# A change to a kernel

A Trainium2 kernel in raw Bass. Each change is traced through the code before it is run; then its result is given, and at the end why.

## The inputs

From the reference program:

~~~python
kernel_name = 'mk_seq_preln_d1_jaxref_r4_7b0c52'
~~~

The reference program's inputs, by name, type and shape:

~~~text
L0_attn_x: float32 [2, 2048, 256]
L0_attn_Wq: float32 [256, 256]
L0_attn_Wk: float32 [256, 256]
L0_attn_Wv: float32 [256, 256]
L0_attn_Wb: float32 [256, 4]
L0_attn_conv_q: float32 [256, 1, 4]
L0_attn_conv_k: float32 [256, 1, 4]
L0_attn_conv_v: float32 [256, 1, 4]
L0_attn_g: float32 [64]
L0_attn_Wo: float32 [256, 256]
L0_ffn_centroids: float32 [8, 256]
L0_ffn_routing_bias: float32 [8]
L0_ffn_Wfc_r: float32 [8, 1024, 256]
L0_ffn_Wproj_r: float32 [8, 256, 1024]
L0_ffn_Wfc_sh: float32 [2, 1024, 256]
L0_ffn_Wproj_sh: float32 [2, 256, 1024]
~~~

## The kernel

This version passes the check below. Parts that the changes do not touch are left out, as marked.

~~~python
from contextlib import ExitStack
import numpy as np
import concourse.bass as bass
from concourse import mybir
ALU = mybir.AluOpType
ACT = mybir.ActivationFunctionType
F32 = mybir.dt.float32
F16 = mybir.dt.float16
I32 = mybir.dt.int32
AX_X = mybir.AxisListType.X
P = 128
BATCH, SEQ, D = 2, 2048, 256
TOK = BATCH * SEQ
NH, HD = 4, 64
CH = 64
TAPS = 4
EPS = 1e-5
DB = D // P
GRP = 512
GT = GRP // P
GROUPS = TOK // GRP
ROUNDS = GROUPS // BATCH
GCH = GRP // CH
LEVELS = 6
FF = 1024
FB = FF // P
N_SH, N_RT, TOPK = 2, 8, 2
SLOTS = N_SH + N_RT
PIECE = 1024
PIECES = 2 * DB * FF // PIECE
SH_PIECES = N_SH * PIECES
# ... lines 32 to 38 left out
XT = 256
SLOTS_A = 16
XB = XT // P
X_TILES = TOK // XT
TTOK = TOK // P
FULL_TILES = TOK * TOPK // XT
PAIR_TILES = N_RT * P // XT
R_TILES = FULL_TILES + PAIR_TILES
IDX_COLS = R_TILES * XB
# ... lines 48 to 52 left out
FED = 7
FED_ROWS = [row_tile(n, 0) for n in range(FED)]
REST_ROWS = [row_tile(n, 1) for n in range(FED)] + [row_tile(n, h) for n in range(FED, GROUPS) for h in range(GRP // XT)]
EARLY = 5
FINAL = len(REST_ROWS) - EARLY
G_EARLY, G_ROUTED = FED, FED + EARLY
G_FINAL = G_ROUTED + R_TILES
U_EARLY, U_ROUTED = N_SH * FED, N_SH * (FED + EARLY)
U_FINAL = U_ROUTED + R_TILES
PEELED = 8
L_TILES = R_TILES + N_SH * FINAL
# ... lines 64 to 78 left out
class Ring:
    def __init__(self, banks, fills, sem_full, sem_empty):
        self.banks, self.fills = banks, fills
        self.at = {name: i for i, (name, _) in enumerate(fills)}
        self.sem_full, self.sem_empty = sem_full, sem_empty
        self.count = {e: sum(o == e for _, o in fills) for e in sem_empty}
# ... lines 85 to 87 left out
    def full(self, n, name):
        return self.sem_full, n * len(self.fills) + self.at[name] + 1
# ... lines 90 to 123 left out
class Tile:
    def __init__(self, g, rows=None, k=None, half=None):
        self.g, self.rows, self.k, self.half = g, rows, k, half
# ... lines 127 to 133 left out
    def par(self):
        return self.k if self.half is not None else self.g % 2
    @property
    def turn(self):
# ... lines 138 to 144 stand in the diff
        if self.g < G_ROUTED:
            return N_SH * self.g + e
        return N_SH * (self.g - G_FINAL) + U_FINAL + e
    def unit_par(self, e=0):
# ... lines 149 to 158 left out
def routed_tile(i):
    return Tile(G_ROUTED + i)
def looped_tile(k, j):
    g = G_ROUTED + j
    return Tile(2 * k + g, None, g % 2, k + g // 2)
def final_tile(v):
    return Tile(G_FINAL + v, REST_ROWS[EARLY + v])
def late_units(eng, turn, up, down, between=None, spare=None, looped=L_TILES):
# ... lines 167 to 185 left out
    pairs = (looped - 2 - PEELED) // 2
    with eng.Fori(PEELED // 2, PEELED // 2 + pairs) as k:
        for j in range(2):
            up(looped_tile(k, j + 1), 0)
            turn(looped_tile(k, j + 2))
# ... lines 191 to 206 stand in the diff
            own = ((back, t - 2, GROUPS), (tail, t - 3, GROUPS), (front, t - 1, GROUPS), (ahead, t, GROUPS))
            fed = ((down, t - 5, FED), (up, t - 4, FED))
            for stage, n, last in (fed + own if lead else own + fed):
                if stage and 0 <= n < last:
# ... lines 211 to 214 left out
def build(nc, x, w_proj, conv_w, g_col, w_o, cent, bias, w_ffn,
          ident, lvl_masks, eye2, head_sel, head_ones, block_tri, row_iota, tile_iota, pref, lane_iota, col_iota, tok_base, part_iota, out):
    ctx = ExitStack()
    with ctx:
        def sb(name, shape, dt=F32):
            return ctx.enter_context(nc.sbuf_tensor(name, shape, dt))
        def sem(name):
            return ctx.enter_context(nc.semaphore(name))
# ... lines 223 to 229 stand in the diff
        arena_used = [0]
        def early(*shape):
            n = int(np.prod(shape))
            assert arena_used[0] + n <= N_RT * PIECES * PIECE, (arena_used, n)
# ... lines 234 to 243 left out
        def carve(room, start, shape, dt=F32):
            n = int(np.prod(shape)) // (2 if dt == F16 else 1)
            a = room[:, start:start + n]
            a = a.bitcast(dt) if dt != F32 else a
            if len(shape) > 1:
                names = "abcd"[:len(shape)]
                a = a.rearrange(f"p ({' '.join(names)}) -> p {' '.join(names)}",
                                **{k: z for k, z in zip(names[1:], shape[1:])})
            return a, start + n
        late = 0
        xg, bt, yo, xs, hs = [], [], [], [], []
        for tiles, shape, dt in ((xg, (XB, D), F32), (bt, (XB, D), F32), (yo, (XB, D), F32),
                                 (xs, (2, DB, XT), F16), (hs, (2, FB, XT), F16)):
            for _ in range(2):
                tile, late = carve(late_room[:], late, shape, dt)
                tiles.append(tile)
# ... lines 260 to 271 stand in the diff
                            ("used", (N_RT,)), ("half", (N_RT,)), ("start", (N_RT,)), ("shift", (N_RT,)),
                            ("ends", (2 * N_RT,)), ("first", (1,))):
            scr[name], at = carve(arena, at, shape)
        scr["cmp"], _ = carve(arena, at, (N_RT, X_TILES))
        for name, shape in (("laneh", (TTOK, P)), ("colh", (2, TTOK, IDX_COLS))):
            scr[name], at = carve(arena, at, shape, F16)
# ... lines 278 to 303 stand in the diff
        kr_room = early(GT * D)
        Kr = kr_room.rearrange("p (d t) -> p d t", d=DB)
        xn = kr_room.rearrange("p (k d) -> p k d", k=GT)
# ... lines 307 to 316 left out
        for rooms, shape in ((X, (GT, P)), (QT, (DB, GRP)), (VT, (DB, GRP)), (KT, (DB, GRP)), (Kt, (GT, D)), (th, (DB, GRP))):
# ... lines 318 to 328 left out
        xl, _ = carve(late_room[:], 0, (GT, D))
# ... lines 330 to 360 left out
        ps = ctx.enter_context(nc.psum_tensor("ps", [P, 8, 512], F32))
# ... lines 362 to 421 left out
        gelu_done = sem("gelu_done")
        h_high = sem("h_high")
        h_low = sem("h_low")
# ... lines 425 to 430 stand in the diff
        scored = sem("scored")
        route = sem("route")
        mask_ready = sem("mask_ready")
# ... lines 434 to 436 left out
        routed = sem("routed")
        lanes_hot = sem("lanes_hot")
        cols_hot = sem("cols_hot")
# ... lines 440 to 451 stand in the diff
                  {"act": sem("front_act"), "dve": sem("front_dve")})
        bk = Ring([ps[:, b, :] for b in (2, 3)], BACK_FILLS, sem("back_full"),
                  {"act": sem("back_act"), "dve": sem("back_dve")})
# ... lines 455 to 457 left out
        rank_bank = ps[:, 7, :]
# ... lines 459 to 467 left out
        def rows_of(ap, t):
            return ap[bass.ds(t * XT, XT), :].rearrange("(k p) d -> p k d", p=P)
# ... lines 470 to 484 left out
        def settled(eng, s, value):
            eng.wait_ge(s, value)
            eng.sem_inc(passed, 1)
        block = ctx.enter_context(nc.Block())
        @block.sync
        def _(sp):
            def load_ahead(n):
                if n:
                    sp.wait_ge(xn_ready, GT * n)
                sp.dma_start(xl, tokens(x, n)).then_inc(xl_in[n % BATCH], 16)
            def load_shared_piece(p):
                if p >= 2:
                    sp.wait_ge(w_split, p - 1)
                sp.dma_start(wstage[:, p % 2, :], w_ffn[p:p + 1].rearrange("a p n -> p (a n)")).then_inc(w_in[p % 2], 16)
            load_ahead(0)
            for dst, src in ((wp_stage, w_proj), (cw, conv_w), (idt[:], ident), (masks, lvl_masks),
                             (minus2i, eye2), (wo, w_o), (gcol, g_col), (cen, cent), (headsel, head_sel),
                             (headones, head_ones)):
                sp.dma_start(dst, src).then_inc(const_in, 16)
# ... lines 504 to 510 left out
            def load_base(t):
                if t.g >= 2:
                    before = t.g - 2 if t.g < G_FINAL + 2 else None
                    if t.g < G_ROUTED:
                        sp.wait_ge(y_out, N_SH * before + 1)
                    elif before is not None:
                        sp.wait_ge(y_out, U_ROUTED)
                    else:
                        sp.wait_ge(y_out, t.unit() - N_SH * 2 + 1)
                sp.dma_start(bt[t.par], rows_of(base_d, t.rows)).then_inc(base_in[t.par], 16)
            def load_tile(t):
                if t.turn >= 2:
                    sp.wait_ge(x_turned, t.turn - 1)
                sp.dma_start(xg[t.par], rows_of(x2n_d, t.rows)).then_inc(x_loaded[t.par], 16)
            def store_acc(t):
                sp.wait_ge(y_out, t.unit(N_SH - 1) + 1)
                sp.dma_start(rows_of(acc_d, t.rows), yo[t.par]).then_inc(y_stored[t.par], 16)
            def load_piece(p):
                if p >= 2:
                    sp.wait_ge(rw_low, p - 1)
                else:
                    sp.wait_ge(w_split, SH_PIECES)
                src = w_ffn[SH_PIECES + p:SH_PIECES + p + 1].rearrange("a p n -> p (a n)")
                sp.dma_start(wstage[:, p % 2, :], src).then_inc(rw_in[p % 2], 16)
            PIECES_AT = {(6, 0): range(0, 4), (6, 1): range(4, 7), (6, 2): range(7, 8), (6, 3): range(8, 9),
                         (7, 0): range(9, 12), (7, 1): range(12, 15), (7, 2): range(15, 16)}
            for n in range(GROUPS):
                b = n % BATCH
                if n:
                    sp.wait_ge(tokens_out[1 - b], 32 * ((n + 1) // 2))
                sp.dma_start(xr, tokens(x, n)).then_inc(xr_in[b], 16)
                if n == GROUPS - 1:
                    sp.wait_ge(xn_ready, GT * GROUPS)
                    load_tile(early_tile(0))
                    load_tile(early_tile(1))
                    sp.wait_ge(*bk.full(GROUPS - 1, f"Z{LEVELS - 1}"))
                    for dst, src in ((scr["rc"], block_tri), (scr["prefc"], pref), (scr["biasc"], bias),
                                     (scr["kc"], row_iota), (scr["tc"], tile_iota), (scr["lanec"], lane_iota),
                                     (scr["colc"], col_iota), (scr["tilec"], tok_base), (scr["partc"], part_iota)):
                        sp.dma_start(dst, src).then_inc(route_in, 16)
# ... lines 551 to 558 left out
                sp.wait_ge(x2n_ready, GT * (n + 1))
                sp.dma_start(tokens(x2n_d, n), x2n).then_inc(tokens_out[b], 16)
# ... lines 561 to 564 left out
                sp.wait_ge(base_ready, n + 1)
                sp.dma_start(tokens(base_d, n), xr).then_inc(tokens_out[b], 16)
                for p in PIECES_AT.get((n, 3), ()):
                    load_piece(p)
            for b in range(BATCH):
                sp.wait_ge(tokens_out[b], 32 * ROUNDS)
# ... lines 571 to 580 left out
            for v in range(EARLY):
                if v + 2 < EARLY:
                    load_tile(early_tile(v + 2))
                for e in range(N_SH):
                    load_before(N_SH * v + e)
# ... lines 586 to 632 stand in the diff
            pool.memset(minus_half, -0.5).then_inc(consts_made, 1)
            for b in range(BATCH):
                pool.memset(hist[b], 0.0).then_inc(consts_made, 1)
                pool.memset(Sd[b], 0.0).then_inc(consts_made, 1)
# ... lines 637 to 655 left out
            def tail(slot, n, b):
# ... lines 657 to 659 left out
                if slot == 3:
                    pool.wait_ge(q_sq, DB * (n + 1))
                    pool.wait_ge(o_own_sq, DB * (n + 1))
                    pool.tensor_tensor(osqT, osqT, qsqT, ALU.add).then_inc(o_sq, 1)
# ... lines 664 to 669 left out
                if slot == 12:
                    pool.wait_ge(x2n_ready, GT * n + GT)
                    pool.tensor_tensor(xr, xr, x2n, ALU.add).then_inc(base_ready, 1)
# ... lines 673 to 677 left out
            def gather(t, c, rows):
                pool.indirect_dma_start(
                    out=xg[t.par][:, c], out_offset=None, in_=x2n_d,
                    in_offset=bass.IndirectOffsetOnAxis(ap=rows, axis=0)).then_inc(x_gathered[t.par], 16)
            def gather_static(i):
                t = routed_tile(i)
# ... lines 684 to 696 stand in the diff
                pool.tensor_tensor(hot, hot, scr["tilec"].unsqueeze(2).to_broadcast([P, TTOK, IDX_COLS]),
                                   ALU.mult).then_inc(cols_hot, 1)
# ... lines 699 to 733 stand in the diff
            act.wait_ge(const_in, CONSTS_IN)
            for a in range(DB):
                act.activation(wp[:, 0, a], wp_stage[:, a], ACT.Copy, scale=W_SCALE).then_inc(wp_high, 1)
            def put(ring, n, name, dst):
                act.wait_ge(*ring.full(n, name))
                act.copy(dst, ring.bank(name)).then_inc(ring.empty(n, name)[0], 1)
            def front(slot, n, b):
                def silu(m):
                    i = CONV_ORDER.index(m)
                    act.wait_ge(conv_step, 3 * DB * (TAPS - 1) * n + (TAPS - 1) * (i + 1))
                    at = conv_at(m, b)
                    act.activation(at, at, ACT.Silu).then_inc(silu_done, 1)
                    if m in (2, 3):
                        act.wait_ge(silu_done, 3 * DB * n + i + 1)
                        act.activation(sqK[:, m - DB], at, ACT.Square).then_inc(squares, 1)
# ... lines 749 to 816 left out
            def tail(slot, n, b):
# ... lines 818 to 840 left out
                if slot == 14 and n < FED:
                    act.wait_ge(*tl.empty(n, f"x2nT{DB - 1}"))
                    if n >= 2:
                        act.wait_ge(up_done, 4 * N_SH * (n - 1))
                    act.activation(xs[n % 2][:, 0], x2nT[:, :, 0:XT], ACT.Copy, scale=X_SCALE).then_inc(fed_high, 1)
# ... lines 846 to 894 left out
            def extras(slot, t):
# ... lines 896 to 898 left out
                if (slot, t) == ROUTER_AT:
                    act.wait_ge(kept, 1)
                    act.wait_ge(route_in, 16 * ROUTE_IN)
                    act.activation(scr["sc"], logits[:], ACT.Sigmoid).then_inc(scored, 1)
                    act.wait_ge(route, 1)
                    act.activation(scr["bl"], scr["z"], ACT.Sigmoid).then_inc(scored, 1)
            run_attention(front, back, tail, ahead, up=up_piece, extra=extras)
            def x_high_half(t):
                act.wait_ge(x_turned, t.turn + 1)
                act.wait_ge(up_done, 4 * (t.unit() - (1 if t.routed else N_SH)))
                act.activation(xs[t.par][:, 0].rearrange("p d t -> p (d t)"), turn_bank, ACT.Copy,
                               scale=X_SCALE).then_inc(x_high, 1)
            def unit(n, b):
                gelu(n, 0)
                act.wait_ge(down_done, n - 1)
                for c in range(1, 4):
                    gelu(n, c)
                    high(n, b, c - 1)
                high(n, b, 3)
# ... lines 918 to 930 left out
        def _(pe):
# ... lines 932 to 951 left out
            def head_sums(dst, src):
                for k in range(GT):
                    for d in range(DB):
                        at = k * NH + d * (P // HD)
# ... lines 956 to 1025 left out
            def tail(slot, n, b):
# ... lines 1027 to 1033 left out
                if slot == 1:
# ... lines 1035 to 1037 left out
                    for d in range(DB):
                        own = qk[:, d].rearrange("p c t -> p (c t)") if b else qk[:, d, :, 0]
# ... lines 1040 to 1187 left out
        def _(dve):
# ... lines 1189 to 1213 left out
            def front(slot, n, b):
                def convolve(m):
                    i = CONV_ORDER.index(m)
                    at = 3 * DB * (TAPS - 1) * n + (TAPS - 1) * i
# ... lines 1218 to 1220 left out
                    for t in range(TAPS - 1):
                        if t:
                            dve.wait_ge(conv_step, at + t)
                        dve.scalar_tensor_tensor(conv_at(m, b), pre[:, m, t:t + GRP], cw[:, m, t:t + 1],
                                                 conv_at(m, b), ALU.mult, ALU.add).then_inc(conv_step, 1)
# ... lines 1226 to 1242 left out
                if slot == 8:
                    dve.wait_ge(*fr.empty(n, f"proj{PROJ - 1}"))
                    dve.wait_ge(*fr.empty(n, f"KT{DB - 1}"))
                    dve.scalar_tensor_tensor(KbT, th[b], 1.0, KT[b], ALU.add, ALU.mult).then_inc(kb_ready, 1)
                    dve.wait_ge(silu_done, 3 * DB * n + 2 * DB)
                    dve.scalar_tensor_tensor(vE[b][:, :, 0:b + 1], edge(th[b], b), 1.0, edge(VT[b], b),
                                             ALU.add, ALU.mult).then_inc(edges_kept, 1)
                    dve.wait_ge(kb_ready, n + 1)
                    dve.tensor_copy(kE[b][:, :, 0:b + 1], edge(KbT, b)).then_inc(edges_kept, 1)
                if slot == 9:
# ... lines 1253 to 1256 left out
                    dve.tensor_tensor(XTr, XTr, idt[:].unsqueeze(1).to_broadcast([P, GT, P]), ALU.add).then_inc(x0t_ready, 1)
# ... lines 1258 to 1263 left out
            def back(slot, n, b):
                if slot < 10 and slot % 2:
                    s = slot // 2 + 1
                    dve.wait_ge(*bk.full(n, f"Z{s}"))
                    dve.tensor_tensor(flat(X[b]), flat(X[b]), bk.bank(f"Z{s}"), ALU.add).then_inc(bk.empty(n, f"Z{s}")[0], 1)
                    if s == LEVELS - 1:
                        dve.wait_ge(*bk.empty(n, f"Z{s}"))
                        dve.scalar_tensor_tensor(X[b], X[b], 3.0, minus2i.unsqueeze(1).to_broadcast([P, GT, P]),
                                                 ALU.mult, ALU.add).then_inc(tt_ready, 1)
            def tail(slot, n, b):
# ... lines 1274 to 1276 left out
                if slot == 0:
# ... lines 1278 to 1286 left out
                    for d in range(DB):
# ... lines 1288 to 1291 left out
                        dve.scalar_tensor_tensor(ZB[:, d], th[b][:, d], 1.0, tl.bank(name),
                                                 ALU.add, ALU.mult).then_inc(tl.empty(n, name)[0], 1)
# ... lines 1294 to 1297 left out
                if slot == 2:
# ... lines 1299 to 1301 left out
                    dve.tensor_reduce(PR.rearrange("p a d c -> p (a d c)"),
                                      prod.rearrange("p a d (c t) -> p (a d c) t", t=CH), AX_X, ALU.add).then_inc(chunk_sums, 1)
                    dve.wait_ge(chunk_sums, n + 1)
                    dve.tensor_scalar(PR[:, 0], PR[:, 0], -0.5, 1.0, ALU.mult, ALU.add).then_inc(one_minus, 1)
# ... lines 1306 to 1308 left out
                    for d in range(DB):
                        dve.tensor_tensor_scan(Sd[b][:, d, 1:GCH + 1], PR[:, 0, d], PR[:, 1, d], Sd[b][:, d, 0:1],
                                               ALU.mult, ALU.add).then_inc(scanned, 1)
                    dve.wait_ge(scanned, DB * (n + 1))
                    before = Sd[b][:, :, 0:GCH].unsqueeze(3)
                    at = 8 * it + (3 if b else 0)
                    dve.tensor_tensor(chunks(oT), chunks(QT[b]), before.to_broadcast([P, DB, GCH, CH]), ALU.mult).then_inc(edge_u, 1)
                    own = wu[:, :, :, 0:e]
                    four = lambda a: a[:, :, 0:e].rearrange("p (d c) t -> p d c t", d=DB)
                    dve.tensor_tensor(own, four(kE[b]), before.to_broadcast([P, DB, GCH, e]), ALU.mult).then_inc(edge_u, 1)
                    dve.wait_ge(edge_u, at + 2)
                    dve.tensor_tensor(own, four(vE[b]), own, ALU.subtract).then_inc(edge_u, 1)
                    dve.wait_ge(edge_u, at + 3)
                    dve.wait_ge(*tl.full(n, "corr"))
                    w = 1 if b == 0 else BATCH + 1
                    sums = tl.bank("corr")[:, 0:GCH * w].rearrange("p (c t) -> p c t", t=w).unsqueeze(1)
                    if b:
                        dve.tensor_tensor(cross.unsqueeze(3), own[:, :, :, 0:1], sums[:, :, :, 2:3].to_broadcast([P, DB, GCH, 1]),
                                          ALU.mult).then_inc(edge_u, 1)
                        dve.wait_ge(edge_u, at + 4)
                        flat_own = wu.rearrange("p d c t -> p (d c) t")[:, :, 1:2]
                        dve.scalar_tensor_tensor(flat_own, cross.rearrange("p d c -> p (d c)").unsqueeze(2), -1.5, flat_own,
                                                 ALU.mult, ALU.add).then_inc(edge_u, 1)
                        dve.wait_ge(edge_u, at + 5)
# ... lines 1333 to 1335 left out
                    dve.wait_ge(edge_u, at + (5 if b else 3))
                    dve.scalar_tensor_tensor(edge(oT, b), wu.rearrange("p d c t -> p (d c) t")[:, :, 0:e], 0.5, edge(oT, b),
                                             ALU.mult, ALU.add).then_inc(o_ready, 1)
# ... lines 1339 to 1345 left out
                if slot == 8:
                    dve.wait_ge(xr_in[b], 16 * (it + 1))
                    for h in range(2):
# ... lines 1349 to 1351 left out
                        dve.tensor_tensor(part, part, tl.bank(name), ALU.add).then_inc(tl.empty(n, name)[0], 1)
# ... lines 1353 to 1358 left out
                if slot == 14:
                    dve.wait_ge(*tl.full(n, "logits"))
                    at = b * (TTOK // BATCH) + GT * it
                    dve.tensor_copy(logits[:, at:at + GT, :],
                                    tl.bank("logits")[:, 0:GT * N_RT].rearrange("p (k e) -> p k e", e=N_RT)).then_inc(tl.empty(n, "logits")[0], 1)
# ... lines 1364 to 1382 left out
                dve.scalar_tensor_tensor(lo, up_bank(n, c), H_SCALE, hi, ALU.mult, ALU.subtract).then_inc(h_low, 1)
            def y_shared(t, e):
                n, b = t.unit(e), t.unit_par(e)
# ... lines 1386 to 1392 stand in the diff
                flat = lambda a: a.rearrange("p k d -> p (k d)")
                dve.scalar_tensor_tensor(flat(yo[t.par]), down_bank(b), 1.0 / (H_SCALE * W_SCALE),
                                         flat(bt[t.par] if e == 0 else yo[t.par]), ALU.mult, ALU.add).then_inc(y_out, 1)
# ... lines 1396 to 1410 left out
            def then(ins, s=route):
                step[0] += 1
                ins.then_inc(route, 1)
                dve.wait_ge(route, step[0])
# ... lines 1415 to 1420 left out
                then(dve.tensor_tensor(r["tmp"], r["bl"], over_experts(r["m"]), ALU.is_equal))
                then(dve.tensor_tensor(r["tmp"], r["tmp"], over_tiles(r["prefc"]), ALU.mult))
                then(dve.tensor_reduce(r["mx"], r["tmp"], AX_X, ALU.max))
                then(dve.tensor_tensor(hot, r["tmp"], over_experts(r["mx"]), ALU.is_equal))
            rank = rank_bank[:, 0:TTOK * N_RT].rearrange("p (t e) -> p t e", e=N_RT)
            count = rank_bank[:, TTOK * N_RT:2 * TTOK * N_RT].rearrange("p (t e) -> p t e", e=N_RT)
            def router(part):
                if part == 0:
# ... lines 1429 to 1437 left out
                    dve.tensor_tensor(r["mask"], r["oh1"], r["oh2"], ALU.add).then_inc(mask_ready, 1)
                if part == 1:
# ... lines 1440 to 1447 left out
                    then(dve.tensor_tensor(r["half"], r["inc"][:, TTOK - 1, :], r["used"], ALU.is_gt))
# ... lines 1449 to 1462 left out
                    then(dve.tensor_tensor(r["pos"], r["pos"], over_tiles(r["start"]), ALU.add))
                    then(dve.tensor_tensor(r["over"], r["over"], over_tiles(r["shift"]), ALU.mult))
                    then(dve.tensor_tensor(r["pos"], r["pos"], r["over"], ALU.add))
# ... lines 1466 to 1477 stand in the diff
                    if c:
# ... lines 1479 to 1485 stand in the diff
                                          r["lanec"].unsqueeze(1).to_broadcast([P, LANE_TILES, P]),
                                          r["lanef"][:, c, tiles].unsqueeze(2).to_broadcast([P, LANE_TILES, P]),
                                          ALU.is_equal).then_inc(lanes_hot, 1)
                if part == 5:
                    units = r["tc"].unsqueeze(2).to_broadcast([P, IDX_COLS, 2 * N_RT])
                    ends = r["ends"].unsqueeze(1).to_broadcast([P, IDX_COLS, 2 * N_RT])
                    then(dve.tensor_tensor(r["cmpt"], ends, units, ALU.is_le))
# ... lines 1493 to 1496 left out
                    dve.tensor_scalar(eid[:, 0:IDX_COLS], r["es"], float(PIECES), float(SH_PIECES), ALU.mult, ALU.add).then_inc(routed, 1)
                    for e in range(N_SH):
                        own = eid[:, IDX_COLS:XB * L_TILES].rearrange("p (v e c) -> p v e c", e=N_SH, c=XB)[:, :, e]
                        dve.tensor_scalar(own, r["tc"][:, 0:XB * FINAL].rearrange("p (v c) -> p v c", c=XB), 0.0, float(e * PIECES),
                                          ALU.mult, ALU.add).then_inc(routed, 1)
# ... lines 1502 to 1508 stand in the diff
                    dve.tensor_tensor(score_diff[:], r["s12"][:, 0], r["s12"][:, 1], ALU.subtract).then_inc(picked, 1)
            def split_low(p):
                dve.wait_ge(rw_high, p + 1)
# ... lines 1512 to 1527 left out
                    low(n, b, c)
            def split(k):
                if k == 0:
# ... lines 1531 to 1550 stand in the diff
                    y_shared(t, e)
                    return
                if isinstance(t.g, int) and t.i >= R_TILES:
                    v, e = divmod(t.i - R_TILES, N_SH)
                    y_shared(final_tile(v), e)
                    if e == 0:
# ... lines 1557 to 1570 stand in the diff
                for part in ROUTER_STEPS.get(k, ()):
                    router(part)
            late_units(dve, x_low_half, unit_of, y_of, between=between, spare=split, looped=R_TILES)
def constants():
# ... lines 1575 to 1584 left out
    before = np.stack([(i[:, None] < i[None, :]), np.ones((P, P))], axis=1).astype(np.float32)
    def row(a):
        return np.ascontiguousarray(np.broadcast_to(np.asarray(a, np.float32), (P, len(a))))
    return {
        "ident": eye, "lvl_masks": masks, "eye2": -2.0 * eye, "head_sel": (i[:, None] // HD == np.arange(P // HD)).astype(np.float32), "head_ones": heads, "block_tri": before,
# ... lines 1590 to 1596 stand in the diff
        return np.ascontiguousarray(np.asarray(w).reshape(-1, P, w.shape[-1]).transpose(1, 0, 2))
    conv = np.concatenate([i[f"L0_attn_conv_{c}"].reshape(D, TAPS) for c in "qkv"])
    up = np.concatenate([i["L0_ffn_Wfc_sh"], i["L0_ffn_Wfc_r"]]).transpose(0, 2, 1)
    down = np.concatenate([i["L0_ffn_Wproj_sh"], i["L0_ffn_Wproj_r"]]).transpose(0, 2, 1)
# ... lines 1601 to 1626 left out
~~~

## The check

Each version is built for the chip and then run in the instruction-level simulator with its race detector on. The run must end, and the outputs must be finite and agree with the reference within bounds. A version can fail by a data race, a semaphore race, a deadlock, NaN or inf, wrong values, a read of memory that it has not written, or a refusal by the build. The simulator fills memory that was never written with NaN and refuses most reads of bytes that still belong to an earlier tile.

## Change 1, to the kernel above

~~~diff
--- before.py
+++ after.py
@@ -138,7 +138,10 @@
         return self.g - G_EARLY
     @property
     def stores(self):
-        return self.half if self.half is not None else self.g // 2
+        return self.g // 2 if self.g < G_ROUTED else (G_ROUTED + self.g - G_FINAL) // 2
+    @property
+    def scatters(self):
+        return self.half - G_ROUTED // 2 if self.half is not None else self.i // 2
     def unit(self, e=0):
         if self.routed:
             return self.g + (U_ROUTED - G_ROUTED)
@@ -191,16 +194,13 @@
             down(looped_tile(k, j), 0)
     for k in range(base + PEELED + 2 * pairs, len(units)):
         step(k)
-ACCS, YROWS = 6, 8
-PER_FINAL = XB * G_ROUTED // FINAL
-ACC_TILES = [XB * r + c for r in FED_ROWS + REST_ROWS[:EARLY] for c in range(XB)]
-COMBOS = []
+ACC_ROWS = FED_ROWS + REST_ROWS[:EARLY]
+PER_FINAL = G_ROUTED // FINAL
+assert PER_FINAL * FINAL == G_ROUTED and G_ROUTED % 2 == 0 and R_TILES % 2 == 0
+Y_ROWS = []
 for _v in range(FINAL):
-    COMBOS += [("acc", PER_FINAL * _v + q) for q in range(PER_FINAL)]
-    COMBOS += [("own", _v, c) for c in range(XB)]
-assert len(COMBOS) == TTOK
-def token_tile(combo):
-    return ACC_TILES[combo[1]] if combo[0] == "acc" else XB * REST_ROWS[EARLY + combo[1]] + combo[2]
+    Y_ROWS += ACC_ROWS[PER_FINAL * _v:PER_FINAL * (_v + 1)] + [REST_ROWS[EARLY + _v]]
+SCATTER_LAG = 4
 def run_attention(front, back, tail, ahead, down=None, up=None, extra=None, lead=False):
     for t in range(GROUPS + 4):
         for slot in range(SLOTS_A):
@@ -223,7 +223,7 @@
         base_d = nc.dram_tensor("base_d", (TOK, D), F32).ap()
         x2n_d = nc.dram_tensor("x2n_d", (TOK, D), F32).ap()
         acc_d = nc.dram_tensor("acc_d", (TOK, D), F32).ap()
-        ys_d = nc.dram_tensor("ys_d", (R_TILES * XT, D), F32).ap()
+        yt_d = nc.dram_tensor("yt_d", (TOK * TOPK + IDX_COLS * P, D), F32).ap()
         W = sb("W", [P, SLOTS * PIECES, 2, PIECE], F16)
         arena = W[:, N_SH * PIECES:, :, :].rearrange("p a b c -> p (a b c)").bitcast(F32)
         late_room = sb("late_room", [P, 8192])
@@ -260,12 +260,15 @@
         assert late <= 8192
         at = TABLE_ROOM
         scr = {}
-        for name, shape in (("lanef", (TOPK, TTOK)), ("colf", (TOPK, TTOK)), ("partrow", (IDX_COLS,)),
-                            ("s12", (2, TTOK)), ("p12", (2, TTOK))):
+        for name in ("pos_i", "lane"):
+            scr[name], at = carve(arena, at, (TOPK, TTOK), I32)
+        for name, shape in (("lanef", (TOPK, TTOK)), ("colf", (TOPK, TTOK)), ("s12", (2, TTOK))):
             scr[name], at = carve(arena, at, shape)
         picks = [(name, (TTOK, N_RT)) for name in ("z", "bl", "mask", "inc", "pos", "over")]
-        scr["cmpt"], _ = carve(arena, at, (IDX_COLS, 2 * N_RT))
-        assert IDX_COLS * 2 * N_RT <= len(picks) * TTOK * N_RT
+        scr["cmpt"], beside = carve(arena, at, (IDX_COLS, 2 * N_RT))
+        for name in ("partrow", "second", "empty", "token", "dump"):
+            scr[name], beside = carve(arena, beside, (IDX_COLS,))
+        assert beside - at <= len(picks) * TTOK * N_RT
         for name, shape in (*picks, ("onec", (TTOK,)),
                             ("oh1", (TTOK, N_RT)), ("oh2", (TTOK, N_RT)), ("tmp", (TTOK, N_RT)),
                             ("m", (TTOK,)), ("mx", (TTOK,)), ("nb", (N_RT,)), ("tb", (N_RT,)),
@@ -278,26 +281,26 @@
         assert at <= CONST_ROOM
         at = CONST_ROOM
         for name, shape in (("rc", (2, P)), ("prefc", (N_RT,)), ("biasc", (N_RT,)), ("kc", (X_TILES,)), ("tc", (IDX_COLS,)),
-                            ("lanec", (P,)), ("colc", (IDX_COLS,)), ("tilec", (TTOK,)), ("partc", (1,)),
+                            ("lanec", (P,)), ("colc", (IDX_COLS,)), ("tilec", (TTOK,)), ("partc", (TOPK + 1,)),
                             ("sc", (TTOK, N_RT)), ("es", (IDX_COLS,)), ("behind", (IDX_COLS,))):
             scr[name], at = carve(arena, at, shape)
         assert at <= N_RT * PIECES * PIECE
         score_diff = sb("score_diff", [P, TTOK])
         eid = sb("eid", [P, XB * L_TILES], I32)
-        pos_i = sb("pos_i", [P, 2, TTOK], I32)
-        lane = sb("lane", [P, 2, TTOK], I32)
-        col = sb("col", [P, 2, TTOK], I32)
         wtop = sb("wtop", [P, 2, TTOK])
         idx = sb("idx", [P, IDX_COLS], I32)
+        dst = sb("dst", [P, IDX_COLS], I32)
         gath = sb("gath", [P, 2, XB], I32)
+        scat = sb("scat", [P, 2, XB], I32)
         at = 0
-        acc, yrow = [], []
-        for _ in range(ACCS):
-            tile, at = carve(arena, at, (D,))
+        acc, yt = [], []
+        for _ in ACC_ROWS:
+            tile, at = carve(arena, at, (XB, D))
             acc.append(tile)
-        for _ in range(YROWS):
-            tile, at = carve(arena, at, (TOPK, D))
-            yrow.append(tile)
+        for _ in Y_ROWS:
+            tile, at = carve(arena, at, (XB, TOPK, D))
+            yt.append(tile)
+        assert at <= N_RT * PIECES * PIECE
         pre = early(3 * DB, GRP + TAPS - 1)
         wp = early(DB * PROJ * P).bitcast(F16).rearrange("p (a d m) -> p a d m", a=2, d=DB)
         xnT = early(DB * GRP).bitcast(F16).rearrange("p (a d t) -> p a d t", a=2, d=DB)
@@ -425,6 +428,7 @@
         down_done = sem("down_done")
         y_out = sem("y_out")
         y_stored = [sem(f"y_stored{b}") for b in range(2)]
+        y_scattered = [sem(f"y_scattered{b}") for b in range(2)]
         rw_in = [sem(f"rw_in{b}") for b in range(2)]
         rw_high = sem("rw_high")
         rw_low = sem("rw_low")
@@ -440,12 +444,13 @@
         cols_tagged = sem("cols_tagged")
         table_done = sem("table_done")
         idx_ready = sem("idx_ready")
+        dst_ready = sem("dst_ready")
         x_gathered = [sem(f"x_gathered{b}") for b in range(2)]
         gath_copied = sem("gath_copied")
-        acc_in = [sem(f"acc_in{b}") for b in range(ACCS)]
-        y_in = [sem(f"y_in{b}") for b in range(YROWS)]
+        acc_in = [sem(f"acc_in{b}") for b in range(len(ACC_ROWS))]
+        y_in = [sem(f"y_in{b}") for b in range(len(Y_ROWS))]
         combined = sem("combined")
-        acc_out = [sem(f"acc_out{b}") for b in range(ACCS)]
+        acc_out = sem("acc_out")
         kept = sem("kept")
         passed = sem("passed")
         fr = Ring([ps[:, b, :] for b in (0, 1)], FRONT_FILLS, sem("front_full"),
@@ -586,47 +591,33 @@
                 if v + 2 < EARLY:
                     load_base(early_tile(v + 2))
                 store_acc(early_tile(v))
-            def store_routed(t):
-                sp.wait_ge(y_out, t.unit() + 1)
-                dst = ys_d[bass.ds(t.i * XT, XT), :].rearrange("(k p) d -> p k d", p=P)
-                sp.dma_start(dst, yo[t.par]).then_inc(y_stored[t.par], 16)
-            for i in range(PEELED):
-                store_routed(routed_tile(i))
-            pairs = (R_TILES - 2 - PEELED) // 2
-            with sp.Fori(PEELED // 2, PEELED // 2 + pairs) as k:
-                for j in range(2):
-                    store_routed(looped_tile(k, j))
-            for i in range(PEELED + 2 * pairs, R_TILES):
-                left = R_TILES - 1 - i
-                if left < 2:
-                    load_base(final_tile(1 - left))
-                store_routed(routed_tile(i))
-            def load_acc(a):
-                if a >= ACCS:
-                    sp.wait_ge(acc_out[a % ACCS], 16 * (a // ACCS))
-                sp.dma_start(acc[a % ACCS], acc_d[ACC_TILES[a] * P:(ACC_TILES[a] + 1) * P, :]).then_inc(acc_in[a % ACCS], 16)
+            for v in range(2):
+                load_base(final_tile(v))
+            def load_sums(v):
+                for q in range(PER_FINAL + 1):
+                    at = (PER_FINAL + 1) * v + q
+                    if q < PER_FINAL:
+                        sp.dma_start(acc[PER_FINAL * v + q], rows_of(acc_d, Y_ROWS[at])).then_inc(acc_in[PER_FINAL * v + q], 16)
+                    src = yt_d[TOPK * XT * Y_ROWS[at]:TOPK * XT * (Y_ROWS[at] + 1), :].rearrange("(k p c) d -> p k c d", p=P, c=TOPK)
+                    sp.dma_start(yt[at], src).then_inc(y_in[at], 16)
+            def store_sums(at, sums, done):
+                sp.wait_ge(combined, XB * TOPK * (at + 1))
+                sp.dma_start(rows_of(out, Y_ROWS[at]), sums).then_inc(done, 16)
             for b in range(2):
-                sp.wait_ge(y_stored[b], 16 * sum(g % 2 == b for g in range(G_ROUTED)))
-            for a in range(ACCS):
-                load_acc(a)
+                sp.wait_ge(y_stored[b], 16 * (G_ROUTED // 2))
+                sp.wait_ge(y_scattered[b], 16 * XB * (R_TILES // 2))
+            load_sums(0)
             for v in range(FINAL):
+                if v + 1 < FINAL:
+                    load_sums(v + 1)
                 for q in range(PER_FINAL):
-                    a = PER_FINAL * v + q
-                    sp.wait_ge(combined, TOPK * (COMBOS.index(("acc", a)) + 1))
-                    sp.dma_start(out[ACC_TILES[a] * P:(ACC_TILES[a] + 1) * P, :], acc[a % ACCS]).then_inc(acc_out[a % ACCS], 16)
-                    if q and a - 1 + ACCS < len(ACC_TILES):
-                        load_acc(a - 1 + ACCS)
-                if PER_FINAL * v + PER_FINAL - 1 + ACCS < len(ACC_TILES):
-                    load_acc(PER_FINAL * v + PER_FINAL - 1 + ACCS)
+                    store_sums((PER_FINAL + 1) * v + q, acc[PER_FINAL * v + q], acc_out)
                 if v + 2 < FINAL:
                     load_base(final_tile(v + 2))
-                t = final_tile(v)
-                sp.wait_ge(combined, TOPK * (COMBOS.index(("own", v, XB - 1)) + 1))
-                sp.dma_start(rows_of(out, t.rows), yo[t.par]).then_inc(y_stored[t.par], 16)
-            for a in range(ACCS):
-                sp.wait_ge(acc_out[a], 16 * len(range(a, len(ACC_TILES), ACCS)))
+                store_sums((PER_FINAL + 1) * v + PER_FINAL, yo[final_tile(v).par], y_stored[final_tile(v).par])
+            sp.wait_ge(acc_out, 16 * len(ACC_ROWS))
             for b in range(2):
-                sp.wait_ge(y_stored[b], 16 * sum(g % 2 == b for g in range(G_FINAL + FINAL)))
+                sp.wait_ge(y_stored[b], 16 * (G_ROUTED + FINAL) // 2)
         @block.gpsimd
         def _(pool):
             pool.memset(ones, 1.0).then_inc(consts_made, 1)
@@ -684,13 +675,26 @@
                 pool.wait_ge(x_turned, t.turn - 1)
                 for c in range(XB):
                     gather(t, c, idx[:, XB * i + c:XB * i + c + 1])
-            def gather_looped(k, j):
-                t = looped_tile(k, j)
+            def scatter(t, c, rows):
+                pool.indirect_dma_start(
+                    out=yt_d, out_offset=bass.IndirectOffsetOnAxis(ap=rows, axis=0), in_=yo[t.par][:, c],
+                    in_offset=None).then_inc(y_scattered[t.par], 16)
+            def scatter_static(i):
+                t = routed_tile(i)
+                pool.wait_ge(y_out, t.unit() + 1)
+                for c in range(XB):
+                    scatter(t, c, dst[:, XB * i + c:XB * i + c + 1])
+            def tile_looped(k, j):
+                t, done = looped_tile(k, j), looped_tile(k, j - SCATTER_LAG)
                 pool.wait_ge(x_turned, t.turn - 1)
                 pool.tensor_copy(gath[:, j, :], idx[:, bass.ds(t.i * XB, XB)]).then_inc(gath_copied, 1)
-                settled(pool, gath_copied, t.i - (PEELED - 1))
+                pool.tensor_copy(scat[:, j, :], dst[:, bass.ds(done.i * XB, XB)]).then_inc(gath_copied, 1)
+                settled(pool, gath_copied, t.i * 2 - 2 * (PEELED - 1))
                 for c in range(XB):
                     gather(t, c, gath[:, j, c:c + 1])
+                pool.wait_ge(y_out, done.unit() + 1)
+                for c in range(XB):
+                    scatter(done, c, scat[:, j, c:c + 1])
             for c in range(TOPK):
                 hot = scr["colh"][:, 0]
                 pool.wait_ge(cols_tagged, c + 1)
@@ -699,35 +703,27 @@
             pool.wait_ge(idx_ready, 1)
             for i in range(PEELED):
                 gather_static(i)
+                if i == SCATTER_LAG:
+                    pool.wait_ge(dst_ready, 1)
+                if i >= SCATTER_LAG:
+                    scatter_static(i - SCATTER_LAG)
             pairs = (R_TILES - 2 - PEELED) // 2
             with pool.Fori(PEELED // 2, PEELED // 2 + pairs) as k:
                 for j in range(2):
-                    gather_looped(k, j)
+                    tile_looped(k, j)
             for i in range(PEELED + 2 * pairs, R_TILES):
                 gather_static(i)
+                scatter_static(i - SCATTER_LAG)
             def load_final(q):
                 t = routed_tile(R_TILES + q)
                 pool.wait_ge(x_turned, t.turn - 1)
                 for c in range(XB):
                     rows = REST_ROWS[EARLY + q // N_SH] * XT + c * P
                     pool.dma_start(xg[t.par][:, c], x2n_d[rows:rows + P, :]).then_inc(x_gathered[t.par], 16)
-            FINAL_LOADS = {}
-            for q in range(4, N_SH * FINAL):
-                FINAL_LOADS[((q - 4) // N_SH + 1) * (PER_FINAL + XB) - 1 + q % N_SH * PER_FINAL] = q
-            for q in range(4):
+            for q in range(N_SH * FINAL):
                 load_final(q)
-            for b in range(2):
-                pool.wait_ge(y_stored[b], 16 * sum(g % 2 == b for g in range(G_FINAL)))
-            for k, combo in enumerate(COMBOS):
-                if k >= YROWS:
-                    pool.wait_ge(combined, TOPK * (k - YROWS + 1))
-                t = token_tile(combo)
-                for c in range(TOPK):
-                    pool.indirect_dma_start(
-                        out=yrow[k % YROWS][:, c], out_offset=None, in_=ys_d,
-                        in_offset=bass.IndirectOffsetOnAxis(ap=pos_i[:, c, t:t + 1], axis=0)).then_inc(y_in[k % YROWS], 16)
-                if k in FINAL_LOADS:
-                    load_final(FINAL_LOADS[k])
+                if q < SCATTER_LAG:
+                    scatter_static(R_TILES - SCATTER_LAG + q)
         @block.scalar
         def _(act):
             act.wait_ge(consts_made, CONSTS_MADE)
@@ -1386,7 +1382,9 @@
                 dve.wait_ge(down_done, n + 1)
                 if e == 0:
                     dve.wait_ge(base_in[t.par], 16 * t.shared())
-                    if t.g >= 2:
+                    if G_FINAL <= t.g < G_FINAL + 2:
+                        dve.wait_ge(y_scattered[t.par], 16 * XB * (R_TILES // 2))
+                    elif t.g >= 2:
                         dve.wait_ge(y_stored[t.par], 16 * t.stores)
                 else:
                     dve.wait_ge(y_out, n)
@@ -1466,12 +1464,12 @@
                 if part == 2:
                     for c, hot in enumerate(("oh1", "oh2")):
                         then(dve.tensor_tensor(r["tmp"], r[hot], r["pos"], ALU.mult))
-                        then(dve.tensor_reduce(r["p12"][:, c], r["tmp"], AX_X, ALU.add))
-                    then(dve.tensor_scalar(pos_i[:], r["p12"], -1.0, float(IDX_COLS * P - 1), ALU.mult, ALU.add))
-                    then(dve.tensor_scalar(lane[:], pos_i[:], P - 1, None, ALU.bitwise_and))
-                    then(dve.tensor_copy(r["lanef"], lane[:]))
-                    then(dve.tensor_scalar(col[:], pos_i[:], 7, None, ALU.logical_shift_right))
-                    then(dve.tensor_copy(r["colf"], col[:]))
+                        then(dve.tensor_reduce(r["s12"][:, c], r["tmp"], AX_X, ALU.add))
+                    then(dve.tensor_scalar(r["pos_i"], r["s12"], -1.0, float(IDX_COLS * P - 1), ALU.mult, ALU.add))
+                    then(dve.tensor_scalar(r["lane"], r["pos_i"], P - 1, None, ALU.bitwise_and))
+                    then(dve.tensor_copy(r["lanef"], r["lane"]))
+                    then(dve.tensor_scalar(r["pos_i"], r["pos_i"], 7, None, ALU.logical_shift_right))
+                    then(dve.tensor_copy(r["colf"], r["pos_i"]))
                 hot, tagged = r["colh"][:, 0], r["colh"][:, 1]
                 if part in (3, 4):
                     c = part - 3
@@ -1479,7 +1477,7 @@
                         dve.wait_ge(table_done, 1)
                     own = r["colf"][:, c].unsqueeze(2).to_broadcast([P, TTOK, IDX_COLS])
                     then(dve.tensor_tensor(hot, r["colc"].unsqueeze(1).to_broadcast([P, TTOK, IDX_COLS]), own, ALU.is_equal))
-                    dve.tensor_scalar(tagged, hot, r["partc"], None, ALU.mult).then_inc(cols_tagged, 1)
+                    dve.tensor_scalar(tagged, hot, r["partc"][:, c:c + 1], None, ALU.mult).then_inc(cols_tagged, 1)
                     for q in range(TTOK // LANE_TILES):
                         tiles = slice(LANE_TILES * q, LANE_TILES * (q + 1))
                         dve.tensor_tensor(r["laneh"][:, tiles],
@@ -1502,7 +1500,15 @@
                 if part == 6:
                     dve.wait_ge(table_done, TOPK)
                     then(dve.tensor_copy(r["partrow"], rank_bank[:, IDX_COLS:2 * IDX_COLS]))
-                    dve.tensor_tensor(idx[:], rank_bank[:, 0:IDX_COLS], r["partrow"], ALU.add).then_inc(idx_ready, 1)
+                    then(dve.tensor_scalar(r["second"], r["partrow"], P + 0.5, None, ALU.is_gt))
+                    then(dve.tensor_tensor(r["token"], rank_bank[:, 0:IDX_COLS], r["partrow"], ALU.add))
+                    then(dve.scalar_tensor_tensor(r["token"], r["second"], -float(P), r["token"], ALU.mult, ALU.add))
+                    dve.tensor_scalar(idx[:], r["token"], -1.0, 0.0, ALU.add, ALU.max).then_inc(idx_ready, 1)
+                    then(dve.tensor_scalar(r["empty"], r["partrow"], 0.5, None, ALU.is_lt))
+                    then(dve.tensor_scalar(r["dump"], r["colc"], float(P), r["partc"][:, TOPK:TOPK + 1], ALU.mult, ALU.add))
+                    then(dve.tensor_tensor(r["dump"], r["dump"], r["empty"], ALU.mult))
+                    then(dve.scalar_tensor_tensor(r["token"], r["token"], float(TOPK), r["second"], ALU.mult, ALU.add))
+                    dve.scalar_tensor_tensor(dst[:], r["token"], -float(TOPK), r["dump"], ALU.add, ALU.add).then_inc(dst_ready, 1)
                     for c, hot in enumerate(("oh1", "oh2")):
                         then(dve.tensor_tensor(r["tmp"], r[hot], r["sc"], ALU.mult))
                         then(dve.tensor_reduce(r["s12"][:, c], r["tmp"], AX_X, ALU.add))
@@ -1531,20 +1537,15 @@
                     router(1)
                 for p in pieces_of(k):
                     split_low(p)
-            def combine(k):
-                combo, slot = COMBOS[k], k % YROWS
-                dve.wait_ge(y_in[slot], 16 * TOPK * (k // YROWS + 1))
-                if combo[0] == "acc":
-                    dve.wait_ge(acc_in[combo[1] % ACCS], 16 * (combo[1] // ACCS + 1))
-                    sums = acc[combo[1] % ACCS]
-                else:
-                    sums = yo[final_tile(combo[1]).par][:, combo[2]]
-                t = token_tile(combo)
+            def combine(q, sums):
+                dve.wait_ge(y_in[q], 16)
                 for c in range(TOPK):
-                    if c:
-                        dve.wait_ge(combined, TOPK * k + c)
-                    dve.scalar_tensor_tensor(sums, yrow[slot][:, c], wtop[:, c, t:t + 1], sums,
-                                             ALU.mult, ALU.add).then_inc(combined, 1)
+                    for k in range(XB):
+                        t = XB * Y_ROWS[q] + k
+                        if c and not k:
+                            dve.wait_ge(combined, XB * (TOPK * q + c))
+                        dve.scalar_tensor_tensor(sums[:, k], yt[q][:, k, c], wtop[:, c, t:t + 1], sums[:, k],
+                                                 ALU.mult, ALU.add).then_inc(combined, 1)
             def y_of(t, e):
                 n, b = t.unit(e), t.unit_par(e)
                 if not t.routed:
@@ -1557,14 +1558,17 @@
                         if v == 0:
                             dve.wait_ge(tops_ready, TOPK)
                         for q in range(PER_FINAL):
-                            combine(COMBOS.index(("acc", PER_FINAL * v + q)))
+                            dve.wait_ge(acc_in[PER_FINAL * v + q], 16)
+                            combine((PER_FINAL + 1) * v + q, acc[PER_FINAL * v + q])
                     else:
                         dve.wait_ge(y_out, n + 1)
-                        for c in range(XB):
-                            combine(COMBOS.index(("own", v, c)))
+                        combine((PER_FINAL + 1) * v + PER_FINAL, yo[final_tile(v).par])
                     return
                 dve.wait_ge(down_done, n + 1)
-                dve.wait_ge(y_stored[t.par], 16 * t.stores)
+                if isinstance(t.g, int) and t.i < 2:
+                    dve.wait_ge(y_stored[t.par], 16 * (G_ROUTED // 2))
+                else:
+                    dve.wait_ge(y_scattered[t.par], 16 * XB * t.scatters)
                 dve.tensor_scalar(yo[t.par].rearrange("p k d -> p (k d)"), down_bank(b),
                                   1.0 / (H_SCALE * W_SCALE), None, ALU.mult).then_inc(y_out, 1)
             def between(k):
@@ -1590,7 +1594,7 @@
         "row_iota": row(XT * np.arange(X_TILES) + P), "tile_iota": row(IDX_COLS - 1 - np.arange(IDX_COLS)),
         "pref": row(N_RT - np.arange(N_RT)),
         "lane_iota": row(np.arange(P)), "col_iota": row(np.arange(IDX_COLS)), "tok_base": row(P * np.arange(TTOK)),
-        "part_iota": i[:, None].astype(np.float32),
+        "part_iota": np.stack([i + 1, i + P + 1, i + TOK * TOPK + TOPK], axis=1).astype(np.float32),
     }
 def laid_out(i):
     def split(w):
~~~

### Trace

1. Hunks in order.
- Tile: `stores` rewritten, `scatters` added.
- Constants: ACCS, YROWS and COMBOS give way to `ACC_ROWS`, `Y_ROWS`, `SCATTER_LAG = 4`.
- DRAM: `ys_d` becomes `yt_d`.
- Scratch: `pos_i` and `lane` move into the arena; `partrow`, `second`, `empty`, `token`, `dump` lie behind `cmpt`; `partc` gets 3 columns.
- SBUF: `dst` and `scat` added; `acc` and `yt` are carved from the arena.
- Semaphores: `y_scattered`, `dst_ready`, more `acc_in` and `y_in`, one `acc_out`.
- SP: routed stores removed; `load_sums` and `store_sums` added.
- Pool: scatters added, combine gathers removed.
- DVE: yo waits, router parts 2, 3, 4 and 6, `combine`, `y_of`.
- Host: `part_iota`.

2. Numbers. R_TILES = 32 + 4 = 36 and IDX_COLS = 72. REST_ROWS has 9 entries, so FINAL = 4, G_ROUTED = 12, G_FINAL = 48, U_ROUTED = 24. PER_FINAL = 3 and 3*4 = 12, so the assert holds. Y_ROWS has 16 entries.

3. Space. `acc` takes 12*2*256 = 6144 words and `yt` takes 16*2*2*256 = 16384; together 22528 of 32768. `cmpt` is 1152 words and the five tables 360, so 1512 against 1536. The table head shrinks from 328 to 320 words. CONST_ROOM is left out; its contents grow by two words. Private SBUF shrinks. Semaphores grow by 12; the total cannot be formed.

4. Do the moved tables hit live data? `partrow` lies inside the old `pos`, and the last tables inside `over`. `pos` is used in parts 1 and 2 and `over` in part 1, while the new writes are in part 6. `s12` replaces `p12` in part 2 and is rewritten in part 6 after `then` waits. `pos_i` is shifted in place only after `lane` was taken from it. Closed.

5. Index arithmetic. The tag is p+1 for the first choice and p+129 for the second, at most 256, exact in fp16. `second` tests > 128.5. `token` becomes tile*128 + p + 1, so `idx` is that minus 1, and an empty slot gives max(-1, 0) = 0. `dst` is 2*(tok+1) + second - 2 = 2*tok + c. An empty slot gives -2 + 8194 + 128*col + p = 8192 + 128*col + p, at most 17407, and `yt_d` has 8192 + 9216 = 17408 rows. All destinations are unique, which the Trainium skill's DMA page requires of an indirect scatter.

6. Can `token` be rewritten while the `idx` instruction reads it? Three `then` instructions on the same FIFO engine, each with a wait, come between. The later reads of the new `token` follow its wait. Only one PSUM operand appears per instruction. Closed.

7. Layout of the reload. `"(k p c) d -> p k c d"` gives row 512*Y + 2*(128k + p) + c, which is 2*token + c. `wtop[:, c, t]` uses t = 2*Y + k, the same token tile. All 8192 token rows are scattered before the load, because SP waits for `16 * XB * (R_TILES // 2)` = 576 on both parities.

8. Scatter coverage. Peeled i = 4..7 scatter 0..3. The loop has 13 pairs, k = 4..16, so i = 8..33 scatter 4..29. Statics 34 and 35 scatter 30 and 31, and the final loads q = 0..3 scatter 32..35. `looped_tile(k, j-4)` at k = 4, j = 0 has g = 2*4+8 = 16, i = 4, parity 0. Complete.

9. Slot guards on `yo`. Looped `scatters` = k + 6 - 6 = k: tile 8 waits 32*4, meaning tiles 0, 2, 4, 6. Tiles 0 and 1 wait `y_stored` 96, six early stores each. Final v = 0, 1 wait 576; v = 2 waits 16*7. The next scatter on a parity needs the next y_out, so no wait can be filled early. The last `y_stored` wait is 16*16//2 = 128 = 8 stores. Closed.

10. Does the lag deadlock? y_of(i) needs scatter(i-2), issued at pool step i+2 after gather(i+2), which needs tile i turned. The order in a step is up, turn, then down, so tile i is turned in step i-2. Near the end, scatter(35) follows `load_final(3)`, which needs tile 37 turned in step 35, before y(36). The first `combine` waits for `y_in`, which needs scatter(35) and y_out(35), both earlier. SP loads base v+2 after the acc stores of v. No cycle.

11. Arena reuse at the end. `load_sums` writes over routed weights. It waits on scatters, which follow y_out, which follows `down_done` of every routed unit. Final tiles take shared pieces outside the arena. Closed.

12. `combine` counts: q runs 0..15 in order, with four increments each. The c = 1 wait is 2*(2q+1) = 4q+2, covering both c = 0 writes. SP's wait is 4*(at+1). `acc_in` and `y_in` are single-use, and `acc_out` is read only at its total of 192. Closed.

13. Loop tables. At i = 8 two copies raise `gath_copied` to 2 and `settled` asks 16-14 = 2; at i = 9 it asks 4. The RAW to the DMAs holds. Reuse of `gath[:, j]` is behind `x_turned`.

14. Is reuse of `scat[:, 0]` at i = 10 ordered after scatter(4), issued at i = 8? The copy follows x_turned(8) and y_out(5). Completion of scatter(4) is first waited on by DVE before y(6), while turn(8) precedes down(6). So the DMA's completion is not ordered before the copy.
What reads `scat` is descriptor generation: the Trainium skill's DMA page says a Q7 pair generates SWDGE descriptors on the Pool queue. The copy stands later on the same in-order queue. The GPSIMD page, however, warns that consecutive Pool instructions are no barrier between cores. Between them stand gather 9, a settled wait and the y_out(5) wait. The generated descriptors must exist before the data moves, but no semaphore states it. This stays a possible race, dependent on how long the offsets count as being read.

15. Weighing. Indices, counts, space and waits all close with numbers. The riskiest new access is the rewrite of `scat[:, j, :]`; no completion wait covers it, and only the Pool order in which the scatter's descriptors are generated stands behind it. The scatter source `yo` is closed by `dve.wait_ge(y_scattered[t.par], 16 * XB * t.scatters)`. The forecast is a pass, with a data race on `scat` as the main alternative.

Verdict before the run: it passes the check (chance of passing: 66 in 100).

### Result

The version failed with a data race.

~~~text
RaceCondition: Single-core race (core 0)
WRITE(scat) without proper synchronization with prior op READ(scat) that updates y_scattered0 to 80, but this WRITE only waited on y_scattered0 >= 64.
Prior Instruction I-676 :  PL DMACopy out=[dt.float32@yt_d_set:[[256, 17408], [1, 256]]] in=[dt.float32@late_room_set+2048:[[8192, 128], [1, 256]], dt.int32@scat_set:[[4, 128], [1, 1]], R[Pool_last_index_674]] queue=qPoolDynamic mode=Copy oob_is_err=True cce_op=AluOpType.bypass single_packet=False ant_dge_precooked=False  update:S[y_scattered0]+=16
Current Instruction I-652 :  PL TensorCopy out=[dt.int32@scat_set:[[4, 128], [1, 2]]] in=[dt.int32@dst_set:R[Pool_tmp_659][[72, 128], [1, 2]]]  update:S[gath_copied]++1
~~~

## Trying a fix

Step 14 found this: the `scat` copy (I-652) rewrites offsets still read by the scatter (I-676) that takes `y_scattered0` to 80, with only 64 waited for. The copy can itself await `16 * XB * done.scatters`, which is 96 at k = 5.

~~~diff
--- before.py
+++ after.py
@@ -689,4 +689,5 @@
                 pool.wait_ge(x_turned, t.turn - 1)
                 pool.tensor_copy(gath[:, j, :], idx[:, bass.ds(t.i * XB, XB)]).then_inc(gath_copied, 1)
+                pool.wait_ge(y_scattered[done.par], 16 * XB * done.scatters)
                 pool.tensor_copy(scat[:, j, :], dst[:, bass.ds(done.i * XB, XB)]).then_inc(gath_copied, 1)
                 settled(pool, gath_copied, t.i * 2 - 2 * (PEELED - 1))
~~~

For `done` the count is 32 * (k - 2), every earlier scatter of that parity, so both readers of `scat[:, j]` have finished. Those scatters stand earlier on Pool and need only earlier `y_out` counts, so no cycle arises; the next increment comes after the wait. `gath` is covered by `x_turned`, and the static scatters read `dst`. The remaining risk is a fault in the final loads or combines, which the run had not reached; it weighs little. Chance of passing: 87 in 100.

The patched version passed the check.

The run confirms that waiting for `y_scattered` before the `scat` copy ends the data race; the patched version was not run on a chip. It cures the fault and keeps the change whole. The copy stands ahead of `gather(t, c, gath[:, j, c:c + 1])`, so a tile's gather also gives up overlap with the earlier scatter. At k = 4 the wait is not needed for `scat`: the static scatters read `dst`.

## Why change 1 failed

The rule that the check applies, from the message: an indirect DMA counts as reading its offset table until its completion increment. The Trainium skill's DMA page gives that semaphore as the ordering available between two DMAs.

Before the change the combine gathers took their offsets from `pos_i`, which the loop did not rewrite, and routed results left by plain SP stores without a table. Harm on a chip is unclear (not run).

The trace in hindsight. Step 14 found the place and the missing order: "So the DMA's completion is not ordered before the copy." It then weighed "What reads `scat` is descriptor generation" against the GPSIMD page's warning and left a possible race. The forecast leaned on Pool queue order, which the check does not accept as ending that read. Step 15 repeated the gap as "no completion wait covers it" and still forecast a pass.

Sums would have put figures on the missing order; that the read counts until completion is the message's rule, which no sum gives. The DMA names `scat` as an operand and signals through `y_scattered`, so the count that Pool had reached, partly through `y_out`, was the thing to work out.

Step 15 rightly named the rewrite of `scat` as the riskiest access, but its forecast was wrong: the gap exists on every trip from i = 10. Its "Indices, counts, space and waits all close with numbers" was false too, since the order behind `scat` had not closed in step 14 and step 3 had left the semaphore total open.

Step 13's contrast holds as far as printed: reuse of `gath` has `pool.wait_ge(x_turned, t.turn - 1)`, which likely follows the gather's completion. By the message, that wait did not cover the scatter that takes `y_scattered0` to 80.

To carry over. When an indirect DMA's offset table is rewritten in a loop, treat the table as read until that DMA's completion increment, and compute which value the rewriting engine has reached, through other engines' waits if need be.
